# A change to a kernel

A Trainium2 kernel in raw Bass for eight cores. Each change is traced through the code before it is run; then its result is given, and at the end why.

## The inputs

From the reference program:

~~~python
kernel_name = 'mk_conv_preact_d2_conv_nchw384_r4_d43596'
_drawn_inputs = setup_inputs
def setup_inputs(seed: int=0):
    np.random.seed(seed)
    _w = jnp.asarray
    def _rec_inputs():
        import jax
        import jax.numpy as jnp
        _gk = jax.random.key(seed)
        x = -0.0001538 + 1 * jax.random.normal(jax.random.fold_in(_gk, 1), (16, 96, 32, 32), jnp.float32)
        return x
    x = _rec_inputs()
    def _L0_conv_setup():
        import jax, jax.numpy as jnp
        import numpy as np
        B, C, H, W = (16, 96, 32, 32)
        NUM_HEADS = 8
        HEAD_DIM = C // NUM_HEADS
        SCALE = HEAD_DIM ** (-0.5)
        key = jax.random.key(seed)
        k0, k1, k2, k3 = jax.random.split(key, 4)
        s = 0.02
        return {'x': jax.random.normal(k0, (B, C, H, W), dtype=jnp.float32), 'w_qkv': jax.random.normal(k1, (3 * C, C), dtype=jnp.float32) * s, 'w_proj': jax.random.normal(k2, (C, C), dtype=jnp.float32) * s, 'b_proj': jax.random.normal(k3, (C,), dtype=jnp.float32) * s}
    _L0_conv_all = _L0_conv_setup()
    _L0_conv_in = {k: v for k, v in _L0_conv_all.items() if k in ('w_qkv', 'w_proj', 'b_proj')}
    del _L0_conv_all
    def _L1_conv_setup():
        import jax, jax.numpy as jnp
        import numpy as np
        B, C, H, W = (32, 96, 28, 28)
        E, HID, K = (4, 96, 2)
        key = jax.random.key(seed)
        ks = jax.random.split(key, 5)
        x = jax.random.normal(ks[0], (B, C, H, W), jnp.float32)
        gate_w = jax.random.normal(ks[1], (C, E), jnp.float32) * 0.02
        gate_b = jnp.zeros((E,), jnp.float32)
        w1 = jax.random.normal(ks[2], (E, HID, C), jnp.float32) * 0.02
        b1 = jnp.zeros((E, HID), jnp.float32)
        w2 = jax.random.normal(ks[3], (E, C, HID), jnp.float32) * 0.02
        b2 = jnp.zeros((E, C), jnp.float32)
        return {'x': x, 'gate_w': gate_w, 'gate_b': gate_b, 'w1': w1, 'b1': b1, 'w2': w2, 'b2': b2}
    _L1_conv_all = _L1_conv_setup()
    _L1_conv_in = {k: v for k, v in _L1_conv_all.items() if k in ('gate_w', 'gate_b', 'w1', 'b1', 'w2', 'b2')}
    del _L1_conv_all
    return {'x': x, 'L0_conv_w_qkv': _L0_conv_in['w_qkv'], 'L0_conv_w_proj': _L0_conv_in['w_proj'], 'L0_conv_b_proj': _L0_conv_in['b_proj'], 'L1_conv_gate_w': _L1_conv_in['gate_w'], 'L1_conv_gate_b': _L1_conv_in['gate_b'], 'L1_conv_w1': _L1_conv_in['w1'], 'L1_conv_b1': _L1_conv_in['b1'], 'L1_conv_w2': _L1_conv_in['w2'], 'L1_conv_b2': _L1_conv_in['b2']}
def setup_inputs(seed=0):
    import zlib
    import numpy as np
    out = dict(_drawn_inputs(seed))
    spreads = {'L1_conv_gate_b': (0.0, 0.8), 'L1_conv_b1': (0.0, 0.324), 'L1_conv_b2': (0.0, 0.1)}
    factors = {'L0_conv_w_qkv': 8.0,
     'L0_conv_w_proj': 8.0,
     'L0_conv_b_proj': 3.049,
     'L1_conv_gate_w': 8.0}
    for name, (base, spread) in spreads.items():
        noise = np.random.default_rng([zlib.crc32(name.encode()), seed]).standard_normal(out[name].shape)
        drawn = base * np.exp(spread * noise) if base else spread * noise
        out[name] = jnp.asarray(drawn.astype(out[name].dtype))
    for name, factor in factors.items():
        out[name] = (out[name] * factor).astype(out[name].dtype)
    return out
~~~

## The kernel

This version passes the check below. Parts that the changes do not touch are left out, as marked.

~~~python
import struct
from contextlib import ExitStack
import concourse.bass as bass
from concourse import mybir
ALU = mybir.AluOpType
ACT = mybir.ActivationFunctionType
AX = mybir.AxisListType
F32 = mybir.dt.float32
BF16 = mybir.dt.bfloat16
I32 = mybir.dt.int32
CORES = 8
B, C, H, W = 16, 96, 32, 32
OWN = B // CORES
OTHERS = B - OWN
PASSES = OTHERS // OWN
N = H * W
NH, D = 8, 12
HG = 4
UNITS = NH // HG
GROUP = D * HG
SCALE = float(D) ** -0.5
P = 128
HALF = 512
HALVES = N // HALF
KT = N // P
QT = HALF // P
PARTS = 3
PAIRS = PARTS * PARTS * D
ROWS = PAIRS + PARTS
ONES0 = 96
VW = 32
LW = VW // UNITS
DW = NH * HALF // P
E, HID, K = 4, 96, 2
BLK = E * HID // P
SHARE = P // E
TWO_ONES = struct.unpack("f", struct.pack("I", 0x3F803F80))[0]
GRP = 3
# ... lines 39 to 44 stand in the diff
ALL = OWN * STEPS
UNIT = KT
NUNITS = ALL // UNIT
# ... lines 48 to 60 stand in the diff
def steps_end(m):
# ... lines 62 to 80 stand in the diff
NORM = STATS + 2
GATE = ALL + 1
# ... lines 83 to 87 left out
Y_BANKS = (MXB, MXB + 1, MXB + 2, ACC, MXB)
# ... lines 89 to 91 left out
def redo(b, what, half=None):
    return REDO * b + what if half is None else REDO * b + REDO_HALF + 6 * half + what
def misc_jobs(mixing):
    at = {}
    def put(slot, *job):
        at.setdefault(slot, []).append(job)
    for r in range(OWN):
        put(FIRST_MEANS + 2 * r, "mean", r)
        put(FIRST_MEANS + 2 * r + 1, "dev", r)
# ... lines 101 to 108 stand in the diff
    put(NORM + 2, "dev", OWN)
    put(GATE, "gate", 0)
    if mixing:
        for i, slot in enumerate(HIDDEN_SLOTS):
# ... lines 113 to 122 left out
        for half in range(HALVES):
# ... lines 124 to 127 left out
def wait(eng, sem, value):
    if value > 0:
        eng.wait_ge(sem, value)
def search_place(t, i):
    _, tile, tiles, first = MAXIMA[share(t)]
    h, r = divmod(HG * (t - first) + i, tiles * HALVES)
    return h, tile + r // HALVES, r % HALVES
def attention_mixture_kernel(nc, x, x_rest, wqk, wv, wp, gw, gb, w1, b1, w2, b2, b2_tiles, ident, gavg, spread_den,
                             one_row, expert_rows, out):
    with ExitStack() as ctx:
        def sb(name, shape, dt=F32):
            return ctx.enter_context(nc.sbuf_tensor(name, shape, dt))
        def fixed(name):
            return ctx.enter_context(nc.semaphore(name))
        pass_sems = []
        def sem(name):
            pass_sems.append(fixed(name))
            return pass_sems[-1]
        ps = ctx.enter_context(nc.psum_tensor("ps", [P, 8, HALF], F32))
        X = sb("X", [C, OWN, N])
        xn = sb("xn", [C, OWN, N])
        Qs = sb("Qs", [P, OWN, HALVES, UNITS, HG, HALF], BF16)
        Ks = sb("Ks", [P, OWN, UNITS, HG, N], BF16)
        V = [sb(f"V{i}", [P, KT, NH, VW]) for i in range(OWN)]
        qkf = sb("qkf", [C, 2, N])
        rest = qkf[:].rearrange("c w (i n) -> c (w i) n", n=HALF)
        parts_all = sb("parts_all", [P, 2, PARTS, N], BF16)
        parts = parts_all[0:C]
        probs = sb("probs", [P, 2, HG, HALF])
        acc_sb = [sb(f"acc_sb{i}", [P, HALF]) for i in range(HALVES)]
        den = [sb(f"den{i}", [P, HALF]) for i in range(HALVES)]
        lc = [sb(f"lc{i}", [P, DW]) for i in range(HALVES)]
# ... lines 160 to 165 stand in the diff
        mts = sb("mts", [MR, P])
        mparts = sb("mparts", [MR, PARTS, P], BF16)
        identity = sb("identity", [P, P])
        gavg_sb = sb("gavg_sb", [C, C])
        wqk_sb = sb("wqk_sb", [C, 2, C])
# ... lines 171 to 181 left out
        ones = sb("ones", [P, P])
        warm = sb("warm", [P, P + HALF], BF16)
        tables = sb("tables", [P, 2])
# ... lines 185 to 187 left out
        dev, var, sd, nt, sc, bi = (sb(n, [C, ROUNDS]) for n in ("dev", "var", "sd", "nt", "sc", "bi"))
# ... lines 189 to 192 left out
        scale = sb("scale", [P, OWN, KT])
# ... lines 194 to 206 left out
        coef = [sb(f"coef{k}", [P, E, KT]) for k in range(K)]
# ... lines 208 to 219 stand in the diff
        arrived = fixed("arrived")
        go = {n: fixed(f"go_{n}") for n in ("pe", "act", "dve", "pool")}
        queued, shifted = fixed("queued"), sem("shifted")
        saved, more_in, redone, stored_again = fixed("saved"), fixed("more_in"), fixed("redone"), fixed("stored_again")
        x_in = [[sem(f"x_in{b}{i}") for i in range(HALVES)] for b in range(OWN)]
# ... lines 225 to 239 stand in the diff
        mparts_ready = sem("mparts_ready")
        mrow_in = [sem(f"mrow_in{i}") for i in range(2)]
        st_ready, exp_done, pv_done, acc_out = sem("st_ready"), sem("exp_done"), sem("pv_done"), sem("acc_out")
        lc_in, rl_ready, r_out, l_in = sem("lc_in"), sem("rl_ready"), sem("r_out"), sem("l_in")
        den_ready, on_ready = sem("den_ready"), sem("on_ready")
        first_spread, first_spread_out = sem("first_spread"), sem("first_spread_out")
        h_xn, e_in, e_out = sem("h_xn"), sem("e_in"), sem("e_out")
        scale_ready, cnt_in = sem("scale_ready"), sem("cnt_in")
        hid_ready, hid_out = sem("hid_ready"), sem("hid_out")
# ... lines 249 to 293 stand in the diff
                for k in range(PARTS):
                    sp.wait_ge(mparts_ready, PARTS * m + k + 1)
                    sp.dma_start(Qs[PAIRS + k:PAIRS + k + 1, b, half, g, :, tile * P:(tile + tiles) * P],
                                 mparts[0:HG * tiles, k, :]).then_inc(mrow_in[m % 2], 16)
            def collect_den(hh):
                half = hh % HALVES
                sp.wait_ge(acc_out, hh + 1)
                sp.dma_start(lc[half][:], acc_sb[half][D:P:LW, :]).then_inc(lc_in, 16)
            def spread_den_rows(hh):
                half = hh % HALVES
                sp.wait_ge(rl_ready, hh + 1)
                sp.dma_start(r_dram[half].rearrange("h (c w) -> (h c) w", w=DW), lc[half][:]).then_inc(r_out, 16)
# ... lines 306 to 341 stand in the diff
                todo[3 * UNIT + 1] = [(load_image_parts, 1)]
                for slot in sorted(todo):
# ... lines 344 to 378 stand in the diff
            run_pass()
            results = [(b, i, slice(i * HALF, (i + 1) * HALF)) for b in range(OWN) for i in range(HALVES)]
# ... lines 381 to 415 left out
        def _(pe):
            def run_pass(mixing):
                jobs, number = misc_jobs(mixing)
                def turn(*job):
# ... lines 420 to 426 stand in the diff
                def dev_(r):
                    pe.wait_ge(gn_in, 2 * r + 2)
                    turn("dev", r)
                    pe.matmul(ps[0:C, MISC, 0:1], gavg_sb[:], dev[:, r:r + 1],
                              start=True, stop=True).then_inc(misc_ready, 1)
# ... lines 432 to 442 stand in the diff
                    turn("v", b, i)
                    n = KT // 2
                    for k in range(n):
                        kt = i * n + k
                        mm = pe.matmul(ps[:, MISC, k * C:(k + 1) * C], xn[:, b, kt * P:(kt + 1) * P], wv_sb[:],
                                       start=True, stop=True)
                    mm.then_inc(misc_ready, 1)
# ... lines 450 to 457 stand in the diff
                    pe.wait_ge(negm_ready, m + 1)
                    turn("max", m)
                    pe.transpose(ps[0:rows, MISC, 0:P], negm[m % 2][:, 0:rows], identity[:]).then_inc(misc_ready, 1)
# ... lines 461 to 532 left out
                def do_jobs(slot):
                    for job in jobs.get(slot, ()):
                        does[job[0]](*job[1:])
                def score_t(a, j):
                    m = share(a)
                    u, tile, tiles, first = MAXIMA[m]
                    b, half, g = unit(u)
                    queries = tiles * P
# ... lines 541 to 546 stand in the diff
                        pe.wait_ge(exp_done, score + 1)
                    elif searched is not None:
                        pe.wait_ge(max_done, searched + 1)
                    for n in range(QT // tiles):
                        kt = (a - first) * (QT // tiles) + n
                        mm = pe.matmul(ps[:, bank, n * queries:(n + 1) * queries],
                                       Ks[0:ROWS, b, g, j, kt * P:(kt + 1) * P],
                                       Qs[0:ROWS, b, half, g, j, tile * P:tile * P + queries], start=True, stop=True)
                    mm.then_inc(st_ready, 1)
                def score_m(t, i):
# ... lines 557 to 568 stand in the diff
                              start=True, stop=True).then_inc(mx_ready, 1)
                def prob_v(a, part):
                    u, tile, tiles, first = MAXIMA[share(a)]
# ... lines 572 to 574 left out
                    todo = {1: (0,), 2: (1,), 3: (2, 3)}[part] if several == QT else (0,) if part == (2 if a < LATE // HG else 3) else ()
# ... lines 576 to 584 left out
                    for n in todo:
                        kt = (a - first) * several + n
                        for j in range(HG):
                            mm = pe.matmul(ps[VW * j:VW * (j + 1), ACC, tile * P:tile * P + queries],
                                           V[b][:, kt, HG * g + j, :], probs[:, a % 2, j, n * queries:(n + 1) * queries],
# ... lines 590 to 611 stand in the diff
                    for j in range(HG):
                        if a is not None:
# ... lines 614 to 616 left out
                        if a and j:
# ... lines 618 to 625 stand in the diff
                done, spreads = 0, 0
# ... lines 627 to 691 left out
        def _(act):
            def run_pass(mixing):
# ... lines 694 to 699 left out
                def v(b, i):
# ... lines 701 to 704 left out
                    src = ps[:, MISC, 0:n * C].rearrange("p (k h d) -> p k h d", k=n, d=D)
                    for g in range(UNITS):
                        heads = slice(HG * g, HG * (g + 1))
                        ins = nc.scalar.copy(V[b][:, i * n:(i + 1) * n, heads, LW * g:LW * g + D], src[:, :, heads, :])
                    ins.then_inc(misc_out, 1)
# ... lines 710 to 718 stand in the diff
                    left("max", m)
                    wait(act, mparts_ready, PARTS * m)
                    nc.scalar.copy(mts[0:rows], ps[0:rows, MISC, 0:P]).then_inc(misc_out, 1)
# ... lines 722 to 728 left out
                def do_jobs(slot):
                    for job in jobs.get(slot, ()):
                        if job[0] in does:
                            does[job[0]](*job[1:])
# ... lines 733 to 738 left out
                def copy_acc(hh):
                    act.wait_ge(pv_done, HSTEPS * (hh + 1))
                    wait(act, on_ready, hh - 1)
                    nc.scalar.copy(acc_sb[hh % HALVES][:], ps[:, ACC, :]).then_inc(acc_out, 1)
                deviation(0)
                def first_mid_part(i):
# ... lines 745 to 769 stand in the diff
                        if j == 2:
# ... lines 771 to 778 stand in the diff
                        weight_exp(0)
# ... lines 780 to 786 left out
                if mixing:
# ... lines 788 to 796 left out
                    for slot in range(SLOTS + 5, SLOTS + 8):
# ... lines 798 to 803 stand in the diff
            act.wait_ge(flags_ready, 1)
            done = act.value_load(complete[0:1, 0:1], min_val=0, max_val=1)
            with act.If(done == 0):
# ... lines 807 to 811 left out
                for b in range(OWN):
                    act.wait_ge(redone, redo(b, REDO_COPY))
                    nc.scalar.copy(coef_t[:], ps[0:E * KT, MISC, 0:P]).then_inc(redone, 1)
                    for half in range(HALVES):
                        cols = slice(half * HALF, (half + 1) * HALF)
# ... lines 817 to 822 left out
        def _(dve):
            def over_e(v):
                return v.unsqueeze(2).broadcast_to([P, KT, E])
            def run_pass(mixing):
# ... lines 827 to 862 left out
                def seed(r):
# ... lines 864 to 867 left out
                    nc.vector.tensor_scalar(sc[:, it].bitcast(I32), sc[:, it].bitcast(I32), -1, GUESS,
                                            ALU.mult, ALU.add).then_inc(newton_in, 1)
                def normalise(r, half):
                    cols = slice(half * HALF, (half + 1) * HALF)
                    return nc.vector.tensor_scalar(xn[:, r % OWN, cols], X[:, r % OWN, cols], sc[:, r:r + 1],
                                                   bi[:, r:r + 1], ALU.mult, ALU.add)
# ... lines 874 to 888 stand in the diff
                    left("proj", hh)
                    nc.vector.tensor_tensor(X[:, b, cols], ps[0:C, MISC, :], X[:, b, cols], ALU.add).then_inc(misc_out, 1)
# ... lines 891 to 972 left out
                def do_jobs(slot):
                    for job in jobs.get(slot, ()):
                        if job[0] in does:
                            does[job[0]](*job[1:])
# ... lines 977 to 982 left out
                image_stats(0)
# ... lines 984 to 1012 stand in the diff
                                negm[m % 2][:, 0:HG * tiles].rearrange("p (h t) -> p h t", h=HG),
                                hm[u % 2][:, :, tile:tile + tiles, :], AX.X, ALU.max, negate=True).then_inc(negm_ready, 1)
# ... lines 1015 to 1101 left out
        def _(pool):
            def run_pass(mixing):
# ... lines 1104 to 1131 left out
                def split_max(m):
                    rows = HG * MAXIMA[m][2]
                    pool.wait_ge(misc_out, number["max", m] + 1)
                    if m:
                        pool.wait_ge(mrow_in[(m - 1) % 2], 16 * PARTS * ((m - 1) // 2 + 1))
                    split([mparts[0:rows, i, :] for i in range(PARTS)], mts[0:rows], max_parts)
                def split_qk(which):
# ... lines 1139 to 1149 stand in the diff
                    pool.wait_ge(l_in, 16 * (hh + 1))
                    if hh >= HALVES:
                        pool.wait_ge(misc_ready, number["proj", hh - HALVES] + 1)
                    nc.gpsimd.tensor_tensor(on[half][:], acc_sb[half][:], den[half][:], ALU.mult).then_inc(on_ready, 1)
                todo = {}
                for m in range(len(MAXIMA)):
# ... lines 1156 to 1165 stand in the diff
                todo[UNIT + 2] = [(split_qk, 0)]
# ... lines 1167 to 1170 left out
                if mixing:
                    for half in range(HALVES):
                        cols = slice(half * HALF, (half + 1) * HALF)
                        pool.wait_ge(y_out, half + 1)
# ... lines 1175 to 1180 stand in the diff
                for g in range(UNITS):
                    ins = nc.gpsimd.memset(V[i][:, :, HG * g:HG * (g + 1), LW * g + D:LW * g + D + 1], 1.0)
                ins.then_inc(set_up, 1)
            nc.gpsimd.memset(ones[:], 1.0).then_inc(set_up, 1)
# ... lines 1185 to 1202 left out
    wqk = np.stack([w[i].reshape(UNITS, HG, D, C).transpose(3, 0, 2, 1).reshape(C, C) for i in range(2)], axis=1)
# ... lines 1204 to 1231 left out
    for core in range(CORES):
# ... lines 1233 to 1241 left out
~~~

## The check

Each version is built for the chip and then run in the instruction-level simulator with its race detector on. The run must end, and the outputs must be finite and agree with the reference within bounds. A version can fail by a data race, a semaphore race, a deadlock, NaN or inf, wrong values, a read of memory that it has not written, or a refusal by the build. The simulator fills memory that was never written with NaN and refuses most reads of bytes that still belong to an earlier tile.

## Change 1, to the kernel above

~~~diff
--- before.py
+++ after.py
@@ -39,6 +39,7 @@
 EPS = 1e-5
 DURING_SEARCH = OWN
 GUESS = 0x5F3759DF
+LEAST = -3.0e38
 NEWTON_STEPS = 3
 ROUNDS = 2 * OWN
 STEPS = KT * UNITS * HALVES
@@ -48,13 +49,14 @@
 HSTEPS = UNITS * KT
 LEAD = 11
 SLOTS = ALL + LEAD
-START = 5
-FIRST_SHARES = (1,) * QT
-MAXIMA = tuple((0, sum(FIRST_SHARES[:i]), n, sum(FIRST_SHARES[:i]) * UNIT // QT)
-               for i, n in enumerate(FIRST_SHARES)) + tuple((u, 0, QT, UNIT * u) for u in range(1, NUNITS))
+SHARED = HG * QT
+MAXIMA = tuple((u, 0, QT, UNIT * u) for u in range(NUNITS))
 SC, MXB, ACC, MISC = 0, 3, 6, 7
 ROT = 3
-FIRST_BANKS = (SC, SC + 1, SC + 2, ACC)
+PAD_BANKS = (SC, SC + 1, SC + 2)
+PIECE_BANKS = (MXB + 2, ACC, ACC, ACC)
+SECOND_BANKS = (SC, SC + 1, SC + 2, ACC)
+SECOND = {UNIT: (0,), UNIT + 1: (1,), UNIT + 2: (2, 3)}
 FIRST_MEANS = -5
 def share(t):
     return max(m for m, (_, _, _, first) in enumerate(MAXIMA) if first <= t)
@@ -62,19 +64,19 @@
     _, _, tiles, first = MAXIMA[m]
     return first + tiles * UNIT // QT
 def attended(slot):
-    if slot >= UNIT + LEAD:
-        return slot - LEAD
-    return {START + a * (UNIT + LEAD - START) // UNIT: a for a in range(UNIT)}.get(slot)
+    return slot - LEAD if slot >= LEAD else None
+def searched(t):
+    return SHARED + HG * (t - UNIT)
 LATE = HG * (ALL - LEAD)
-LATE_RING = (SC, SC + 1, SC + 2, MXB + 1, MXB + 2, MXB)
+LATE_RING = (SC, SC + 1, SC + 2, MXB, MXB + 1, MXB + 2)
 SCORE_BANKS = [SC + i % ROT for i in range(LATE)] + [
     LATE_RING[(LATE % ROT + n) % len(LATE_RING)] for n in range(HG * LEAD)]
 def tile_before(i):
     before = [n for n in range(i) if SCORE_BANKS[n] == SCORE_BANKS[i]]
     if before:
         return before[-1], None
-    searched = [m for m in range(HG * ALL) if MXB + m % ROT == SCORE_BANKS[i]]
-    return None, searched[-1] if searched else None
+    last = [m for m in range(searched(ALL)) if MXB + m % ROT == SCORE_BANKS[i]]
+    return None, last[-1] if last else None
 def acc_slot(hh):
     return LEAD + HSTEPS * (hh + 1)
 STATS = acc_slot(1) + 13
@@ -101,8 +103,8 @@
     for m in range(len(MAXIMA)):
         put(steps_end(m), "max", m)
     for i in range(2):
-        put(i - 1, "v", 0, i)
-        put(START + 1 + 3 * i, "v", 1, i)
+        put(UNIT - 2 + i, "v", 0, i)
+        put(UNIT + 1 + i, "v", 1, i)
     for hh in range(OWN * HALVES - 1):
         put(acc_slot(hh) + 8, "proj", hh)
     put(NORM, "mean", OWN)
@@ -160,6 +162,8 @@
         den_t = sb("den_t", [P, QT * NH])
         den_rows = sb("den_rows", [P, QT * P])
         on = [sb(f"on{i}", [P, HALF]) for i in range(HALVES)]
+        q0, k1, kd = on[0], den[0], den[1]
+        raise_by = probs[:].rearrange("p t h n -> p (t h) n")
         MR = HG * QT
         hm = [sb(f"hm{i}", [P, HG, QT, HALVES]) for i in range(2)]
         negm = [sb(f"negm{i}", [P, MR]) for i in range(2)]
@@ -208,12 +212,12 @@
         coef_t = sb("coef_t", [E * KT, P])
         expert_sb = sb("expert_sb", [E * KT, KT, P])
         b2_tiles_sb = sb("b2_tiles_sb", [E * KT, KT, C])
-        q_dram = nc.dram_tensor("q_scratch", (OWN, HALVES, UNITS, PARTS * D, HG * HALF), BF16).ap()
-        k_dram = nc.dram_tensor("k_scratch", (OWN, UNITS, PARTS * D, HG * N), BF16).ap()
+        q_dram = nc.dram_tensor("q_scratch", (OWN, HALVES, PARTS, UNITS, D, HG * HALF), BF16).ap()
+        k_dram = nc.dram_tensor("k_scratch", (OWN, PARTS, UNITS, D, HG * N), BF16).ap()
         r_dram = nc.dram_tensor("r_scratch", (HALVES, NH, HALF), F32).ap()
         queue = nc.dram_tensor("queue", (OTHERS, C, N), F32).ap()
         queue_next = nc.dram_tensor("queue_next", (OTHERS - OWN, C, N), F32).ap()
-        w_first, w_in = [fixed(f"w_first{i}") for i in range(2)], fixed("w_in")
+        w_mean, w_qk, w_in = fixed("w_mean"), fixed("w_qk"), fixed("w_in")
         key_ones, v_zero, set_up, chain_s = fixed("key_ones"), fixed("v_zero"), fixed("set_up"), fixed("chain_s")
         warm_set, flags_ready = fixed("warm_set"), fixed("flags_ready")
         stored = fixed("stored")
@@ -225,15 +229,15 @@
         chain_v, chain_p = sem("chain_v"), sem("chain_p")
         gn_in, gn_sd, gn_out = sem("gn_in"), sem("gn_sd"), sem("gn_out")
         newton_in, newton_out = sem("newton_in"), sem("newton_out")
-        xn_first, xn_ready = sem("xn_first"), sem("xn_ready")
-        first_mm, first_hi, first_rest, first_mid, first_parts = (
-            sem("first_mm"), sem("first_hi"), sem("first_rest"), sem("first_mid"), sem("first_parts"))
-        first_parts_v = sem("first_parts_v")
+        xn_first, xn_ready = [sem(f"xn_first{i}") for i in range(HALVES)], sem("xn_ready")
+        pad_mm, q0_ready, k1_ready, kd_ready = sem("pad_mm"), sem("q0_ready"), sem("k1_ready"), sem("kd_ready")
+        differ, raised_by = sem("differ"), sem("raised_by")
+        first_mm, first_hi, first_rest = sem("first_mm"), sem("first_hi"), sem("first_rest")
+        first_mid, first_mid_p, first_parts = sem("first_mid"), sem("first_mid_p"), sem("first_parts")
         second_mm, second_out, parts_ready = sem("second_mm"), sem("second_out"), sem("parts_ready")
-        k_out = [[sem(f"k_out{b}{g}") for g in range(UNITS)] for b in range(OWN)]
-        q_out = [[[sem(f"q_out{b}{i}{g}") for g in range(UNITS)] for i in range(HALVES)] for b in range(OWN)]
+        k_out = [[sem(f"k_out{b}{k}") for k in range(PARTS)] for b in range(OWN)]
+        q_out = [[sem(f"q_out{b}{i}") for i in range(HALVES)] for b in range(OWN)]
         k_in = [[sem(f"k_in{b}{g}") for g in range(UNITS)] for b in range(OWN)]
-        qk_more = sem("qk_more")
         q_in = [[[sem(f"q_in{b}{i}{g}") for g in range(UNITS)] for i in range(HALVES)] for b in range(OWN)]
         misc_ready, misc_out = sem("misc_ready"), sem("misc_out")
         mx_ready, max_done, negm_ready = sem("mx_ready"), sem("max_done"), sem("negm_ready")
@@ -249,45 +253,37 @@
         y_ready, y_out = sem("y_ready"), sem("y_out")
         res_ready = [sem(f"res_ready{b}") for b in range(OWN)]
         PIECES = ((1, 0), (1, 1), (0, 0), (0, 1))
-        POOL_PIECES, DVE_PIECES = (0, 3), (1, 2)
-        WEIGHTS_FIRST = ((gavg_sb, gavg), (wqk_sb, wqk))
+        K_PIECES, Q_PIECES = (0, 1), (2, 3)
         WEIGHTS = ((wv_sb, wv), (identity, ident), (wp_sb, wp), (gw_sb, gw), (w1_sb, w1), (b1_sb, b1), (w2_sb, w2),
                    (b2_sb, b2), (spread_sb, spread_den), (one_row_sb, one_row))
         W_ALL = 16 * (len(WEIGHTS) + 1)
         WEIGHTS_MORE = ((expert_sb, expert_rows), (b2_tiles_sb, b2_tiles))
-        def k_stored(b, g):
-            return 16 * PARTS if (b, g) == (0, 0) else 16
+        def q_stored(b, half):
+            return 16 * PARTS if (b, half) == (0, 0) else 16
         def unit(u):
             b, i = divmod(u, HALVES * UNITS)
             return b, i // UNITS, i % UNITS
         block = ctx.enter_context(nc.Block())
         @block.sync
         def _(sp):
-            def store_k(b, g, ks=slice(0, PARTS)):
-                sp.dma_start(k_dram[b, g].rearrange("(k d) (h n) -> (d h) k n", d=D, n=N)[:, ks],
-                             parts[g * GROUP:(g + 1) * GROUP, 1, ks]).then_inc(k_out[b][g], 16)
-            def store_q(b, half, g, ks=range(PARTS)):
-                for k in ks:
-                    sp.dma_start(q_dram[b, half, g].rearrange("(d k) (h n) -> d k h n", k=PARTS, n=HALF)[:, k],
-                                 parts[g * GROUP:(g + 1) * GROUP, 0, k, half * HALF:(half + 1) * HALF]).then_inc(
-                                     q_out[b][half][g], 16)
-            def load_k(b, g, pair=None):
-                sp.wait_ge(k_out[b][g], k_stored(b, g))
-                heads = slice(0, HG) if pair is None else slice(2 * pair, 2 * pair + 2)
-                n = (heads.stop - heads.start) * N
-                first = heads.start * N
-                sp.dma_start(Ks[0:PAIRS, b, g, heads].rearrange("p h n -> p (h n)"),
-                             k_dram[b, g, :, first:first + n].unsqueeze(1).broadcast_to(
-                                 [PARTS * D, PARTS, n])).then_inc(qk_more if pair else k_in[b][g], 16)
-            def load_q(b, half, g, pair=None):
-                sp.wait_ge(q_out[b][half][g], 16 * PARTS)
-                heads = slice(0, HG) if pair is None else slice(2 * pair, 2 * pair + 2)
-                n = (heads.stop - heads.start) * HALF
-                first = heads.start * HALF
+            def store_k(b, k):
+                sp.dma_start(k_dram[b, k].rearrange("g d (h n) -> (g d h) n", n=N), parts[:, 1, k]).then_inc(
+                    k_out[b][k], 16)
+            def store_q_part(b, half, k):
+                sp.dma_start(q_dram[b, half, k].rearrange("g d (h n) -> (g d h) n", n=HALF),
+                             parts[:, 0, k, half * HALF:(half + 1) * HALF]).then_inc(q_out[b][half], 16)
+            def store_q(b, half):
+                sp.dma_start(q_dram[b, half].rearrange("k g d (h n) -> (g d h) k n", n=HALF),
+                             parts[:, 0, :, half * HALF:(half + 1) * HALF]).then_inc(q_out[b][half], 16)
+            def load_k(b, g, k):
+                sp.wait_ge(k_out[b][k], 16)
+                sp.dma_start(Ks[k * PARTS * D:(k + 1) * PARTS * D, b, g].rearrange("p h n -> p (h n)"),
+                             k_dram[b, k, g].unsqueeze(1).broadcast_to([D, PARTS, HG * N])).then_inc(k_in[b][g], 16)
+            def load_q(b, half, g):
+                sp.wait_ge(q_out[b][half], q_stored(b, half))
                 for c in range(PARTS):
-                    sp.dma_start(Qs[c * PARTS * D:(c + 1) * PARTS * D, b, half, g, heads].rearrange("p h n -> p (h n)"),
-                                 q_dram[b, half, g, :, first:first + n]).then_inc(
-                                     qk_more if pair else q_in[b][half][g], 16)
+                    sp.dma_start(Qs[c * PARTS * D:(c + 1) * PARTS * D, b, half, g].rearrange("p h n -> p (h n)"),
+                                 q_dram[b, half, :, g].rearrange("k d n -> d k n")).then_inc(q_in[b][half][g], 16)
             def place_max(m):
                 u, tile, tiles, _ = MAXIMA[m]
                 b, half, g = unit(u)
@@ -306,36 +302,32 @@
                 sp.wait_ge(r_out, 16 * (hh + 1))
                 sp.dma_start(den[half][:], r_dram[half].unsqueeze(1).broadcast_to([NH, LW, HALF])).then_inc(l_in, 16)
             def run_pass():
-                sp.wait_ge(first_hi, 2)
-                store_k(0, 0, slice(0, 1))
-                sp.wait_ge(first_hi, 3)
-                store_q(0, 0, 0, (0,))
-                sp.wait_ge(first_mid, 2)
-                store_k(0, 0, slice(1, 2))
-                sp.wait_ge(first_parts, 1)
-                sp.wait_ge(first_parts_v, 1)
-                store_k(0, 0, slice(2, 3))
-                sp.wait_ge(first_mid, 3)
-                store_q(0, 0, 0, (1,))
-                sp.wait_ge(first_parts_v, 2)
-                store_q(0, 0, 0, (2,))
+                sp.wait_ge(first_hi, len(K_PIECES))
+                store_k(0, 0)
+                sp.wait_ge(first_mid, len(K_PIECES))
+                store_k(0, 1)
+                sp.wait_ge(first_hi, len(K_PIECES) + 1)
+                store_q_part(0, 0, 0)
+                sp.wait_ge(first_parts, len(K_PIECES))
+                store_k(0, 2)
+                sp.wait_ge(first_mid_p, 1)
+                store_q_part(0, 0, 1)
                 sp.wait_ge(key_ones, 1)
-                load_k(0, 0, 0)
-                for pair in range(2):
-                    load_q(0, 0, 0, pair)
-                load_k(0, 0, 1)
-                store_k(0, 1)
-                store_q(0, 0, 1)
-                load_k(0, 1)
+                for k in range(PARTS):
+                    load_k(0, 1, k)
+                sp.wait_ge(first_parts, len(K_PIECES) + 1)
+                store_q_part(0, 0, 2)
                 load_q(0, 0, 1)
+                for k in range(PARTS):
+                    load_k(0, 0, k)
+                load_q(0, 0, 0)
                 todo = {}
                 for m in range(len(MAXIMA)):
                     todo.setdefault(steps_end(m) + 0.5, []).append((place_max, m))
                 for hh in range(OWN * HALVES - 1):
                     todo.setdefault(acc_slot(hh) + 0.6, []).append((collect_den, hh))
                     todo.setdefault(acc_slot(hh) + 3.6, []).append((spread_den_rows, hh))
-                todo[0] = [(store_half, 1)]
-                todo[0.2] = [(load_half, 1)]
+                todo[UNIT] = [(store_half, 1), (load_half, 1)]
                 todo[2 * UNIT + 1] = [(store_image, 0)]
                 todo[2 * UNIT + 2] = [(load_image_parts, 0)]
                 todo[3 * UNIT] = [(store_image, 1)]
@@ -344,35 +336,33 @@
                     for do, which in todo[slot]:
                         do(which)
             def store_half(half):
-                sp.wait_ge(first_parts, len(POOL_PIECES))
-                for g in range(UNITS):
-                    store_q(0, half, g)
+                sp.wait_ge(first_parts, len(PIECES))
+                store_q(0, half)
             def load_half(half):
                 for g in range(UNITS):
                     load_q(0, half, g)
             def store_image(qk):
                 sp.wait_ge(parts_ready, PARTS * (qk + 1))
-                for g in range(UNITS):
-                    if qk == 0:
-                        for half in range(HALVES):
-                            store_q(1, half, g)
-                    else:
-                        store_k(1, g)
+                if qk == 0:
+                    for half in range(HALVES):
+                        store_q(1, half)
+                else:
+                    for k in range(PARTS):
+                        store_k(1, k)
             def load_image_parts(qk):
                 for g in range(UNITS):
                     if qk == 0:
                         for half in range(HALVES):
                             load_q(1, half, g)
                     else:
-                        load_k(1, g)
+                        for k in range(PARTS):
+                            load_k(1, g, k)
             def load_image(b, src):
                 for half in range(HALVES):
                     cols = slice(half * HALF, (half + 1) * HALF)
                     sp.dma_start(X[:, b, cols], src[b, :, cols]).then_inc(x_in[b][half], 16)
-            load_image(0, x)
-            for i, (dst, src) in enumerate(WEIGHTS_FIRST):
-                sp.dma_start(dst[:], src).then_inc(w_first[i], 16)
-            load_image(1, x)
+            for b in range(OWN):
+                load_image(b, x)
             for dst, src in WEIGHTS:
                 sp.dma_start(dst[:], src).then_inc(w_in, 16)
             sp.dma_start(gb_sb[:], gb.partition_broadcast(P)).then_inc(w_in, 16)
@@ -420,7 +410,7 @@
                     wait(pe, misc_out, number[job])
                 def mean(r):
                     if r == 0:
-                        pe.wait_ge(w_first[0], 16)
+                        pe.wait_ge(w_mean, 16)
                     pe.wait_ge(gn_in, 2 * r + 1)
                     turn("mean", r)
                     pe.matmul(ps[0:C, MISC, 0:2], gavg_sb[:], mv[:, r], start=True, stop=True).then_inc(misc_ready, 1)
@@ -432,11 +422,34 @@
                 def keep_warm(n, bank):
                     for _ in range(n):
                         pe.matmul(ps[:, bank, :], warm[:, 0:P], warm[:, P:], start=True, stop=True)
-                def project_first(qk, half, i):
-                    pe.wait_ge(w_first[1], 16)
-                    pe.wait_ge(xn_first, half + 1)
-                    pe.matmul(ps[0:C, FIRST_BANKS[i], :], wqk_sb[:, qk, :], xn[:, 0, half * HALF:(half + 1) * HALF],
+                def project_pad(qk, half, i):
+                    pe.wait_ge(w_qk, 16)
+                    pe.wait_ge(xn_first[half], 1)
+                    for j in range(HG):
+                        mm = pe.matmul(ps[VW * j:VW * j + D, PAD_BANKS[i], :], wqk_sb[:, qk, j:GROUP:HG],
+                                       xn[:, 0, half * HALF:(half + 1) * HALF], start=True, stop=True)
+                    mm.then_inc(pad_mm, 1)
+                def project_first(i):
+                    which, half = PIECES[i]
+                    wait(pe, first_rest, i - 1)
+                    pe.matmul(ps[0:C, PIECE_BANKS[i], :], wqk_sb[:, which, :], xn[:, 0, half * HALF:(half + 1) * HALF],
                               start=True, stop=True).then_inc(first_mm, 1)
+                def difference(n):
+                    qt, j = divmod(n, HG)
+                    if n == 0:
+                        pe.wait_ge(q0_ready, 1)
+                        pe.wait_ge(k1_ready, 1)
+                        pe.wait_ge(kd_ready, 1)
+                    wait(pe, raised_by, n - ROT + 1)
+                    pe.matmul(ps[:, SC + n % ROT, :], q0[VW * j:VW * j + D, qt * P:(qt + 1) * P],
+                              kd[VW * j:VW * j + D, :], start=True, stop=True).then_inc(differ, 1)
+                def score_half(n):
+                    qt, j = divmod(n, HG)
+                    if MXB + n % ROT == PIECE_BANKS[0] and n < ROT:
+                        pe.wait_ge(first_rest, 1)
+                    wait(pe, max_done, n - ROT + 1)
+                    pe.matmul(ps[:, MXB + n % ROT, :], q0[VW * j:VW * j + D, qt * P:(qt + 1) * P],
+                              k1[VW * j:VW * j + D, :], start=True, stop=True).then_inc(mx_ready, 1)
                 def v(b, i):
                     if b == 1:
                         pe.wait_ge(xn_ready, 1)
@@ -450,8 +463,10 @@
                 def project_second(i):
                     which, half = PIECES[i]
                     pe.wait_ge(xn_ready, 1)
-                    pe.wait_ge(first_rest, i + 1)
-                    pe.matmul(ps[0:C, FIRST_BANKS[i], :], wqk_sb[:, which, :], xn[:, 1, half * HALF:(half + 1) * HALF],
+                    if i == 0:
+                        pe.wait_ge(raised_by, SHARED)
+                        pe.wait_ge(first_rest, len(PIECES))
+                    pe.matmul(ps[0:C, SECOND_BANKS[i], :], wqk_sb[:, which, :], xn[:, 1, half * HALF:(half + 1) * HALF],
                               start=True, stop=True).then_inc(second_mm, 1)
                 def max_(m):
                     rows = HG * MAXIMA[m][2]
@@ -541,6 +556,8 @@
                     i = HG * a + j
                     if a == first and j == 0:
                         pe.wait_ge(mrow_in[m % 2], 16 * PARTS * (m // 2 + 1))
+                        pe.wait_ge(k_in[b][g], 16 * PARTS)
+                        pe.wait_ge(q_in[b][half][g], 16 * PARTS)
                     bank = SCORE_BANKS[i]
                     score, searched = tile_before(i)
                     if score is not None:
@@ -557,12 +574,10 @@
                     u, tile, tiles, first = MAXIMA[share(t)]
                     b, half, g = unit(u)
                     h, qt, kh = search_place(t, i)
-                    m = HG * t + i
+                    m = searched(t) + i
                     if t % UNIT == 0 and i == 0:
-                        pe.wait_ge(k_in[b][g], 16)
+                        pe.wait_ge(k_in[b][g], 16 * PARTS)
                         pe.wait_ge(q_in[b][half][g], 16 * PARTS)
-                    if t == 1 and i == 0:
-                        pe.wait_ge(qk_more, 16 + 16 * PARTS)
                     wait(pe, max_done, m - ROT + 1)
                     pe.matmul(ps[:, MXB + m % ROT, :], Qs[0:PAIRS, b, half, g, h, qt * P:(qt + 1) * P],
                               Ks[0:PAIRS, b, g, h, kh * HALF:(kh + 1) * HALF],
@@ -590,22 +605,34 @@
                                            start=a % HSTEPS == 0 and n == 0, stop=a % HSTEPS == HSTEPS - 1)
                         if n == several - 1:
                             mm.then_inc(pv_done, 1)
-                keep_warm(8, MXB)
+                for bank in PAD_BANKS:
+                    keep_warm(2, bank)
+                keep_warm(2, MXB)
                 do_jobs(FIRST_MEANS)
                 keep_warm(2, MXB)
                 do_jobs(FIRST_MEANS + 1)
                 keep_warm(8, MXB)
-                for i, (which, half) in enumerate(PIECES):
-                    project_first(which, half, i)
-                keep_warm(18, MXB)
+                project_pad(0, 0, 0)
+                project_pad(1, 1, 1)
                 do_jobs(FIRST_MEANS + 2)
-                keep_warm(2, MXB)
+                project_pad(1, 0, 2)
                 do_jobs(FIRST_MEANS + 3)
-                keep_warm(2, MXB)
-                pe.wait_ge(w_in, W_ALL)
-                do_jobs(-1)
-                keep_warm(2, MXB)
-                for slot in range(SLOTS):
+                for i in K_PIECES:
+                    project_first(i)
+                for n in range(SHARED + 2):
+                    if n == 5:
+                        project_first(2)
+                    if n == 10:
+                        project_first(3)
+                    if n == 13:
+                        pe.wait_ge(w_in, W_ALL)
+                        do_jobs(UNIT - 2)
+                    if n < SHARED:
+                        difference(n)
+                    if n >= 2:
+                        score_half(n - 2)
+                do_jobs(UNIT - 1)
+                for slot in range(UNIT, SLOTS):
                     a = attended(slot)
                     if a == 0:
                         pe.wait_ge(second_out, len(PIECES))
@@ -618,8 +645,8 @@
                             prob_v(a - 1, j)
                         if j == 2:
                             do_jobs(slot)
-                    if slot < len(PIECES):
-                        project_second(slot)
+                    for i in SECOND.get(slot, ()):
+                        project_second(i)
                 keep_warm(3, SCORE_BANKS[HG * (ALL - 1) - 1])
                 for j in range(1, HG):
                     prob_v(ALL - 1, j)
@@ -710,9 +737,8 @@
                 def second_qk(i):
                     which, half = PIECES[i]
                     act.wait_ge(second_mm, i + 1)
-                    act.wait_ge(first_parts, len(POOL_PIECES))
-                    act.wait_ge(first_parts_v, len(DVE_PIECES))
-                    nc.scalar.copy(qkf[:, which, half * HALF:(half + 1) * HALF], ps[0:C, FIRST_BANKS[i], :]).then_inc(
+                    act.wait_ge(first_parts, len(PIECES))
+                    nc.scalar.copy(qkf[:, which, half * HALF:(half + 1) * HALF], ps[0:C, SECOND_BANKS[i], :]).then_inc(
                         second_out, 1)
                 def max_(m):
                     rows = HG * MAXIMA[m][2]
@@ -745,25 +771,48 @@
                     which, half = PIECES[i]
                     act.wait_ge(first_rest, i + 1)
                     nc.scalar.copy(parts[:, which, 1, half * HALF:(half + 1) * HALF], rest[:, i]).then_inc(first_mid, 1)
-                for i, (which, half) in enumerate(PIECES):
+                def first_hi_part(i):
+                    which, half = PIECES[i]
                     act.wait_ge(first_mm, i + 1)
                     nc.scalar.copy(parts[:, which, 0, half * HALF:(half + 1) * HALF],
-                                   ps[0:C, FIRST_BANKS[i], :]).then_inc(first_hi, 1)
-                    if i:
-                        first_mid_part(i - 1)
-                first_mid_part(len(PIECES) - 1)
+                                   ps[0:C, PIECE_BANKS[i], :]).then_inc(first_hi, 1)
+                def raise_(n):
+                    act.wait_ge(differ, n + 1)
+                    wait(act, max_done, n - 2 * HG + 1)
+                    nc.scalar.activation(raise_by[:, n % (2 * HG)], ps[:, SC + n % ROT, :], ACT.Relu).then_inc(raised_by, 1)
+                act.wait_ge(gn_out, 1)
+                nc.scalar.activation(xn[:, 0, HALF:N], X[:, 0, HALF:N], ACT.Identity, bias=bi[:, 0:1],
+                                     scale=sc[:, 0:1]).then_inc(xn_first[1], 1)
+                act.wait_ge(pad_mm, 2)
+                nc.scalar.copy(k1[:], ps[:, PAD_BANKS[1], :]).then_inc(k1_ready, 1)
                 deviation(1)
-                nc.scalar.activation(tables[:, 0:1], tables[:, 0:1], ACT.Exp, scale=0.0)
+                first_hi_part(0)
+                first_hi_part(1)
+                raise_(0)
+                first_mid_part(0)
+                raise_(1)
+                first_mid_part(1)
+                for n in range(2, SHARED):
+                    raise_(n)
+                    if n == 4:
+                        first_hi_part(2)
+                    if n == 8:
+                        first_hi_part(3)
+                    if n == SHARED - 2:
+                        do_jobs(UNIT - 2)
                 act.wait_ge(gn_out, 2)
                 nc.scalar.activation(xn[:, 1, :], X[:, 1, :], ACT.Identity, bias=bi[:, 1:2],
                                      scale=sc[:, 1:2]).then_inc(xn_ready, 1)
-                do_jobs(-1)
-                for slot in range(SLOTS + 1):
+                do_jobs(UNIT - 1)
+                nc.scalar.activation(tables[:, 0:1], tables[:, 0:1], ACT.Exp, scale=0.0)
+                for slot in range(UNIT, SLOTS + 1):
                     a = attended(slot)
                     for j in range(HG):
                         if a is not None and a < ALL:
                             if j == 0:
                                 wait(act, pv_done, a - 1)
+                            if a == 0 and j == 0:
+                                act.wait_ge(max_done, SHARED)
                             act.wait_ge(st_ready, HG * a + j + 1)
                             nc.scalar.activation(probs[:, a % 2, j, :], ps[:, SCORE_BANKS[HG * a + j], :], ACT.Exp,
                                                  scale=SCALE).then_inc(exp_done, 1)
@@ -771,8 +820,8 @@
                             if a and a % HSTEPS == 0:
                                 copy_acc(a // HSTEPS - 1)
                             do_jobs(slot)
-                    if slot < len(PIECES):
-                        second_qk(slot)
+                    for i in SECOND.get(slot, ()):
+                        second_qk(i)
                     if slot == GATE + 1:
                         gate_exp(0)
                     if slot == GATE + 3:
@@ -798,6 +847,8 @@
                         do_jobs(slot)
                 else:
                     weight_exp(1)
+            nc.scalar.dma_start(gavg_sb[:], gavg).then_inc(w_mean, 16)
+            nc.scalar.dma_start(wqk_sb[:], wqk).then_inc(w_qk, 16)
             act.wait_ge(warm_set, 2)
             nc.scalar.activation(tables[:, 1:2], tables[:, 0:1], ACT.Sqrt)
             run_pass(True)
@@ -874,15 +925,17 @@
                 def first_rest_of(i):
                     which, half = PIECES[i]
                     dve.wait_ge(first_hi, i + 1)
-                    nc.vector.tensor_tensor(rest[:, i], ps[0:C, FIRST_BANKS[i], :],
+                    nc.vector.tensor_tensor(rest[:, i], ps[0:C, PIECE_BANKS[i], :],
                                             parts[:, which, 0, half * HALF:(half + 1) * HALF],
                                             ALU.subtract).then_inc(first_rest, 1)
-                def first_last_of(i):
-                    which, half = PIECES[i]
-                    cols = slice(half * HALF, (half + 1) * HALF)
-                    dve.wait_ge(first_mid, i + 1)
-                    nc.vector.tensor_tensor(parts[:, which, 2, cols], rest[:, i], parts[:, which, 1, cols],
-                                            ALU.subtract).then_inc(first_parts_v, 1)
+                def largest(n):
+                    qt, j = divmod(n, HG)
+                    dve.wait_ge(raised_by, n + 1)
+                    dve.wait_ge(mx_ready, n + 1)
+                    tile_ = raise_by[:, n % (2 * HG)]
+                    nc.vector.tensor_tensor_reduce(out=tile_, in0=ps[:, MXB + n % ROT, :], in1=tile_, scale=1.0,
+                                                   scalar=LEAST, op0=ALU.add, op1=ALU.max,
+                                                   accum_out=hm[0][:, j, qt, 0:1]).then_inc(max_done, 1)
                 def proj(hh):
                     b, half = divmod(hh, HALVES)
                     cols = slice(half * HALF, (half + 1) * HALF)
@@ -984,29 +1037,38 @@
                 do_jobs(FIRST_MEANS)
                 do_jobs(FIRST_MEANS + 1)
                 inverse(0)
-                for half in range(HALVES):
-                    normalise(0, half).then_inc(xn_first, 1)
-                for i in range(len(PIECES) - 1):
-                    first_rest_of(i)
-                for i in DVE_PIECES:
-                    first_last_of(i)
-                first_rest_of(len(PIECES) - 1)
+                normalise(0, 0).then_inc(xn_first[0], 1)
                 image_stats(1)
+                dve.wait_ge(pad_mm, 1)
+                nc.vector.tensor_copy(q0[:], ps[:, PAD_BANKS[0], :]).then_inc(q0_ready, 1)
                 do_jobs(FIRST_MEANS + 2)
+                dve.wait_ge(pad_mm, 3)
+                dve.wait_ge(k1_ready, 1)
+                nc.vector.tensor_tensor(kd[:], ps[:, PAD_BANKS[2], :], k1[:], ALU.subtract).then_inc(kd_ready, 1)
                 do_jobs(FIRST_MEANS + 3)
+                first_rest_of(0)
                 inverse(1)
-                for slot in range(SLOTS + 1):
+                first_rest_of(1)
+                for qt in range(QT):
+                    for j in range(HG):
+                        largest(HG * qt + j)
+                    if qt < len(Q_PIECES):
+                        first_rest_of(Q_PIECES[qt])
+                dve.wait_ge(max_done, SHARED)
+                nc.vector.tensor_scalar(negm[0][:].rearrange("p (h t) -> p h t", h=HG), hm[0][:, :, :, 0], -1.0, None,
+                                        ALU.mult).then_inc(negm_ready, 1)
+                for slot in range(UNIT, SLOTS + 1):
                     if slot < ALL:
                         m = share(slot)
                         u, tile, tiles, _ = MAXIMA[m]
                         for i in range(HG):
-                            n = HG * slot + i
+                            n = searched(slot) + i
                             h, qt, kh = search_place(slot, i)
                             dve.wait_ge(mx_ready, n + 1)
                             nc.vector.tensor_reduce(hm[u % 2][:, h, qt, kh:kh + 1], ps[:, MXB + n % ROT, :],
                                                     AX.X, ALU.max).then_inc(max_done, 1)
                         if slot + 1 == steps_end(m):
-                            dve.wait_ge(max_done, HG * (slot + 1))
+                            dve.wait_ge(max_done, searched(slot + 1))
                             if m >= 2:
                                 dve.wait_ge(misc_ready, number["max", m - 2] + 1)
                             nc.vector.tensor_reduce(
@@ -1139,11 +1201,10 @@
                     pool.wait_ge(second_out, 2 if which == 1 else 4)
                     if which == 0:
                         for half in range(HALVES):
-                            for g in range(UNITS):
-                                pool.wait_ge(q_out[0][half][g], 16 * PARTS)
+                            pool.wait_ge(q_out[0][half], q_stored(0, half))
                     else:
-                        for g in range(UNITS):
-                            pool.wait_ge(k_out[0][g], k_stored(0, g))
+                        for k in range(PARTS):
+                            pool.wait_ge(k_out[0][k], 16)
                     split([parts[:, which, i, :] for i in range(PARTS)], qkf[:, which], qk_parts)
                 def normalise_out(hh):
                     half = hh % HALVES
@@ -1156,10 +1217,15 @@
                     todo.setdefault(steps_end(m), []).append((split_max, m))
                 for hh in range(OWN * HALVES - 1):
                     todo.setdefault(acc_slot(hh) + 7.5, []).append((normalise_out, hh))
-                for i in POOL_PIECES:
-                    which, half = PIECES[i]
+                for i, (which, half) in enumerate(PIECES):
                     cols = slice(half * HALF, (half + 1) * HALF)
-                    pool.wait_ge(first_mid, i + 1)
+                    if i in K_PIECES:
+                        pool.wait_ge(first_mid, i + 1)
+                    else:
+                        pool.wait_ge(first_rest, i + 1)
+                        nc.gpsimd.tensor_tensor(parts[:, which, 1, cols], rest[:, i],
+                                                ones[0:C, 0:1].broadcast_to([C, HALF]), ALU.mult).then_inc(first_mid_p, 1)
+                        pool.wait_ge(first_mid_p, i - len(K_PIECES) + 1)
                     nc.gpsimd.tensor_tensor(parts[:, which, 2, cols], rest[:, i], parts[:, which, 1, cols],
                                             ALU.subtract).then_inc(first_parts, 1)
                 todo[NORM + 2.5] = [(newton, DURING_SEARCH)]
@@ -1175,6 +1241,8 @@
                         nc.gpsimd.tensor_tensor(res[:, 0, cols], res[:, 0, cols], X[:, 0, cols], ALU.add).then_inc(res_ready[0], 1)
             nc.gpsimd.memset(Ks[ONES0:P].rearrange("p s g h n -> p (s g h n)").bitcast(F32), TWO_ONES).then_inc(key_ones, 1)
             pool.wait_ge(key_ones, 1)
+            for half in range(HALVES):
+                pool.wait_ge(xn_first[half], 1)
             for i in range(OWN):
                 nc.gpsimd.memset(V[i][:], 0.0).then_inc(v_zero, 1)
                 pool.wait_ge(v_zero, i + 1)
~~~

### Trace

1. Hunks in order.
 - Constants: `MAXIMA` becomes one share per unit; `PIECE_BANKS = (MXB + 2, ACC, ACC, ACC)`; `SECOND_BANKS`; `searched(t)` gives 16 shared maxima, then 4 per step; `v` jobs move to slots 6, 7, 9, 10.
 - Buffers: `q0, k1, kd = on[0], den[0], den[1]`; `raise_by` views `probs` as 8 tiles of 512.
 - DRAM: `q_dram` and `k_dram` are reordered; new semaphores `pad_mm`, `differ`, `raised_by`, `first_mid_p` and others; `xn_first` is split by half.
 - SP: stores and loads go by part; weights `gavg` and `wqk` move to the ACT queue.
 - PE: `project_pad`, `difference`, `score_half`, `project_first` on new banks, and an interleaved loop of 18 trips.
 - ACT: half of xn, `k1`, the hi and mid parts, 16 `raise_`.
 - DVE: `q0`, `kd`, `first_rest_of`, `largest`, the negated maximum.
 - Pool: splits the last parts, with its own mid part for pieces 2 and 3; waits for xn before the V memsets.

2. Layout. `q_dram[b, half, k]` viewed "(g d h) n" has 2·12·4 = 96 rows, matching the 96 rows of `parts`. The host packs `wqk` as `transpose(3, 0, 2, 1)`, so a column is (unit, d, head). `wqk_sb[:, qk, j:GROUP:HG]` takes columns j, j+4, ..., which are the 12 dims of head j in unit 0. The shapes agree. In `load_k`, Ks row 36k + 3d + c holds key part k; in `load_q`, Qs row 36c + 3d + k holds query part k. Every pairing of parts occurs once.

3. Are unwritten PSUM rows read? `project_pad` writes rows 32j to 32j+11 only, while `tensor_copy(q0[:], ps[:, PAD_BANKS[0], :])` reads all 128. The lines `for bank in PAD_BANKS: keep_warm(2, bank)` write all 128 rows of the three banks first. The bytes are written and finite; the matmuls then use only the 12 rows of each head.

4. The arithmetic of the shared search: `raise_` makes relu(q·(k0−k1)), and `largest` adds q·k1 and takes the maximum, so each row gives max(q·k0, q·k1) over 512 columns, hence over all 1024 keys. `LEAST` as seed is harmless. At most one tensor input of `largest` lies in PSUM, `raise_by` being in SBUF, as the Trainium skill's PSUM page demands of VectorE.

5. The ring of `raise_by`: `raise_(8)` rewrites tile 0 after `wait(act, max_done, 1)`, which is `largest(0)`. `raise_(15)` waits for 8. The first exp over `probs` waits `max_done` 16. All reuse is covered.

6. Banks SC..SC+2: `difference(3)` waits `raised_by` 1, so bank 0 has been read by `raise_(0)`. `difference(15)` waits 13. For n = 0, 1, 2 the readers of the pad banks are `q0_ready`, `k1_ready`, `kd_ready`, all waited at n = 0. Banks MXB..: `score_half(3)` waits `max_done` 1; `score_half(2)`, on bank 5, which piece 0 uses, waits `first_rest` 1, and that read follows `first_hi` 1. Fine.

7. Now bank ACC, used by pieces 1, 2 and 3. `project_first(i)` opens with `wait(pe, first_rest, i - 1)`. The readers of piece i−1 are ACT's `first_hi_part(i-1)` and DVE's `first_rest_of(i-1)`; the latter raises `first_rest` to i. For i = 2 the value awaited is 1, which means only that piece 0 (bank 5) has been subtracted. Piece 1's read of ACC by `first_rest_of(1)` would need `first_rest` at 2. Does another wait supply it?

8. Trace PE up to trip n = 5, where `project_first(2)` comes before `difference(5)`.
 - `difference(4)` waits `raised_by` 2, that is `raise_(0)` and `raise_(1)`.
 - `score_half(2)` at n = 4 waits `first_rest` 1 and `max_done` 0, which is no wait.
 - `score_half(0)` and `(1)` wait for nothing.
 
 On ACT the order is `first_hi_part(0)`, `first_hi_part(1)`, `raise_(0)`, `first_mid_part(0)`, `raise_(1)`, `first_mid_part(1)`, then `raise_(2)`. `first_mid_part(0)` waits `first_rest` 1. The wait for `first_rest` 2 sits in `first_mid_part(1)`, after `raise_(1)`. So `raised_by` 2 covers ACT's own read of ACC in `first_hi_part(1)`, but not DVE's.
 
 The first wait that would imply `first_rest` 2 is `difference(5)` (`raised_by` 3) or `score_half(3)` (`max_done` 1, since `largest(0)` stands after `first_rest_of(1)` on DVE). Both are issued after `project_first(2)`. The earlier waits on DVE (`kd_ready`, and the dev job for image 1) come before `first_rest_of(0)` in its queue.

9. How near in time are they? DVE runs `first_rest_of(0)`, then `inverse(1)`, then `first_rest_of(1)`. The body of `inverse` is not printed, but it stands between the two subtractions. Meanwhile PE needs only `first_mid_part(0)` and `raise_(1)` from ACT to reach the write. So the write to `ps[0:C, ACC, :]` may come before or during `first_rest_of(1)`. What is hidden in `inverse` cannot order PE, because PE waits on nothing DVE does after `first_rest_of(0)`. The Trainium skill's PSUM page makes a TensorE write beside a VectorE read of one bank and quadrant a collision, and without that the rest of piece 1 would be taken from piece 2.

10. `project_first(3)` waits 2 where 3 is needed. At n = 10, however, `score_half(7)` of trip 9 has waited `max_done` 5, so `largest(4)`, which follows `first_rest_of(2)` on DVE, is done. ACT's `first_hi_part(2)` follows `raise_(4)`, and `difference(9)` waited `raised_by` 7. That case closes by order; the i = 2 case has no such cover.

11. Deadlock check. `first_hi_part(2)` on ACT follows `raise_(4)` and needs `first_mm` 3, issued by PE at n = 5 after `difference(4)`; no cycle. `first_hi_part(3)` follows `raise_(8)` and needs `project_first(3)` at n = 10, whose predecessors need `raised_by` 7 and `max_done` 5; DVE's `first_rest_of(2)` needs `first_hi` 3. The v job at n = 13 is met by ACT at n = 14, after `raise_(14)`, which needs `difference(14)`; PE passes its `turn` on earlier jobs only. The loop ends.

12. Remaining places. `second_qk` waits `first_parts` 4 before rewriting `qkf`, hence `rest`. `project_second(0)` waits `first_rest` 4 and `raised_by` 16 for its banks. `on[0]` and the `den` tiles are rewritten only after a chain from `pv_done`, which follows all search matmuls in PE order. Pool's `ones` operand is written by Pool before the pass; any wait on it is left out.

13. Weighing: the layout, the search and the rings hold. The one firm fault is `project_first(2)` overwriting bank ACC with only `first_rest` 1 awaited, while DVE's `first_rest_of(1)` still has to read it. Nothing printed orders the two. The detector should report this PSUM race before values are compared.

Verdict before the run: it fails with a data race (chance of passing: 7 in 100).

### Result

The version failed with a data race.

~~~text
PsumBankConflict: PSUM bank conflict (core 0): PE WRITE(ps) and the earlier DVE READ(ps) both use PSUM bank 6, partitions 0-31, and nothing orders them: the earlier instruction is DVE instruction #31 and engine PE is only synchronized with DVE instructions through #25.
Prior Instruction I-5350 : DVE TensorTensor wait:S[first_hi]>=2 out=[dt.float32@qkf_set+512:[[2048, 96], [1, 512]]] in=[dt.float32@ps_set+3072:[[4096, 96], [1, 512]], dt.bfloat16@parts_all_set+3584:[[6144, 96], [1, 512]]] op=AluOpType.subtract  update:S[first_rest]++1
Current Instruction I-564 :  PE Matmult wait:S[first_rest]>=1 out=[dt.float32@ps_set+3072:[[4096, 96], [1, 512]]] in=[dt.float32@xn_set:[[2048, 96], [1, 512]], dt.float32@wqk_sb_set:[[192, 96], [1, 96]]] start_tensor_calc=True stop_tensor_calc=True tile_size=(128, 128) tile_position=(0, 0)  update:S[first_mm]++1
~~~

## Trying a fix

Steps 7 and 8 found this fault. PE instruction I-564, `project_first(2)`, waits only for `first_rest` 1 and writes bank 6, which is `ACC`. DVE instruction I-5350, `first_rest_of(1)`, still reads that bank after `first_hi` 2. The repair tried here makes PE wait for `first_rest` 2; `project_first(3)` gets 3 by the same line.

~~~diff
--- before.py
+++ after.py
@@ -432,5 +432,5 @@
                 def project_first(i):
                     which, half = PIECES[i]
-                    wait(pe, first_rest, i - 1)
+                    wait(pe, first_rest, i if i > 1 else 0)
                     pe.matmul(ps[0:C, PIECE_BANKS[i], :], wqk_sb[:, which, :], xn[:, 0, half * HALF:(half + 1) * HALF],
                               start=True, stop=True).then_inc(first_mm, 1)
~~~

Pieces 2 and 3 now wait for the DVE subtraction of the piece before them, which itself follows ACT's read of the bank. No cycle arises: `difference(5)`, next on PE, already needs `first_rest` 2 through `raise_(2)` behind `first_mid_part(1)`, and trip 9 already implies 3. The risk is a second fault hidden behind the first, likeliest around Pool's use of `ones`, the reused buffers or left-out waits. Chance of passing: 68 in 100.

The patched version passed the check.

The patched version passes, so the order that PE lacked was the fault, and no second one hid behind it; it was not run on a chip. The patch cures the fault. For piece 3 it adds no order, since trip 9 already implies 3. It gives up only the overlap of `project_first(2)` with the subtraction before it. Waiting for 2 at trip 5 before that call would do as well. The patch guessed at no left-out line.

## Why change 1 failed

The deciding rule, from the Trainium skill's PSUM page, is that two engines may not use one bank and quadrant at the same time, so something has to order their accesses. Before the change each piece had its own bank in `FIRST_BANKS`, so no piece had to wait for another.

Results on a chip could be wrong: the page records a collision error and wrong reads, and a write landing first would make the rest of piece 1 from the product of piece 2.

The trace in hindsight. The forecast was right, and steps 7 and 8 decided it. Step 10's cover for i = 3 holds: `score_half(7)` waits `max_done` 5, and `largest(4)` follows `first_rest_of(2)`.

Step 11's "PE passes its `turn` on earlier jobs only" is true as well. The v job of slot 7 at the end also turns on the v job of slot 6, which ACT runs after `raise_(14)`; PE has then issued all 16 differences, so no cycle follows.

Step 9 relied on the left-out body of `inverse` for timing only. Step 12's "all search matmuls" is true only of the shared search, since the later units are still searched after the first `pv_done` chain; its conclusion stands, because only the shared search reads `q0`, `k1` and `kd`. Step 12's doubt about Pool's `ones` stays open in the failing run; the patched version keeps those lines and passes.

To carry over. When a change puts several products on one PSUM bank that used to have a bank each, count for each rewrite which semaphore values the readers of the previous product raise, and check that the writer's own wait, or the waits before it in its queue, imply them all.
